# A change to a kernel

A Trainium2 kernel in raw Bass. Each change is traced through the code before it is run; then its result is given, and at the end why.

## The inputs

From the reference program:

~~~python
kernel_name = 'mk_decoder_postln_d1_seqx_r4_689a29'
~~~

The reference program's inputs, by name, type and shape:

~~~text
x: float32 [8, 256, 512]
fside_S2_0: float32 [256]
ctx_2048: float32 [8, 256, 512]
L0_attn_q1_w: float32 [512, 512]
L0_attn_k1_w: float32 [512, 512]
L0_attn_q2_w: float32 [512, 512]
L0_attn_k2_w: float32 [512, 512]
L0_attn_v_w: float32 [512, 512]
L0_attn_o_w: float32 [512, 512]
L0_attn_lambda_param: float32 [16]
L0_xattn_k: float32 [32, 512]
L0_ffn_w1: float32 [1365, 512]
L0_ffn_w3: float32 [1365, 512]
L0_ffn_w2: float32 [512, 1365]
~~~

## The kernel

This version passes the check below. Parts that the changes do not touch are left out, as marked.

~~~python
from contextlib import ExitStack
import numpy as np
import concourse.bass as bass
from concourse import mybir
F32 = mybir.dt.float32
F16 = mybir.dt.float16
I32 = mybir.dt.int32
ALU = mybir.AluOpType
ACT = mybir.ActivationFunctionType
AX = mybir.AxisListType.X
RMAX = bass.bass_isa.ReduceOp.max
RADD = bass.bass_isa.ReduceOp.add
ds = bass.ds
P = 128
B, S, D = 8, 256, 512
H, HD = 16, 32
KC = D // P
SB = S // P
PER_BLK = P // HD
NBLK = H // PER_BLK
FILTERS, CH = 32, 8
HID = 1365
HC = -(-HID // P)
WCOLS = KC * HC * P
EPS = 1e-5
EXP_MASK = 0x7F800000
RSQRT_SEED = 1597463007.0
Y2_SCALE = 1024.0
G_SCALE = 2.0 ** -24
CX, CQ1, CK1, CQ2, CK2, CV, CO, CK, CLAM = range(9)
NMAX = 9
def wait(eng, sem, value):
    if not (isinstance(value, int) and value <= 0):
        eng.wait_ge(sem, value)
def wait_alone(eng, sem, value, passed):
    if not (isinstance(value, int) and value <= 0):
        eng.wait_ge(sem, value)
        if not isinstance(value, int):
            eng.sem_inc(passed, 1)
class Chain:
    def __init__(self, eng, sem, base=0, passed=None):
        self.eng, self.sem, self.base, self.passed, self.n = eng, sem, base, passed, 0
    def then(self, ins):
        self.n += 1
        ins.then_inc(self.sem, 1)
        wait_alone(self.eng, self.sem, self.base + self.n, self.passed)
RSQRT_STEPS = 1 + 1 + 3 * 4
def rsqrt(chain, eng, out, var, tmp, which=slice(None)):
    safe, square = (x[:, which] for x in tmp)
    chain.then(eng.tensor_scalar(safe, var, EPS, None, ALU.add))
    chain.then(eng.tensor_scalar(out.bitcast(I32), safe.bitcast(I32), -0.5, RSQRT_SEED, ALU.mult, ALU.add))
    for _ in range(3):
        chain.then(eng.tensor_tensor(square, out, out, ALU.mult))
# ... lines 54 to 59 stand in the diff
def x_part(k):
    return slice(k * X_PART, (k + 1) * X_PART)
def weight_hi(act, t, staged, i):
    act.activation(t["w"](0, i), staged, ACT.Copy, scale=t["scale"][:, CQ1 + i:CQ1 + i + 1]).then_inc(t["w_hi_ready"], 1)
def weight_lo(dve, t, staged, i):
    dve.wait_ge(t["w_hi_ready"], i + 1)
    dve.scalar_tensor_tensor(out=t["w"](1, i), in0=staged, scalar=t["scale"][:, CQ1 + i:CQ1 + i + 1],
                             in1=t["w"](0, i), op0=ALU.mult, op1=ALU.subtract).then_inc(t["w_lo_ready"], 1)
def prepare(nc, t, d):
    with ExitStack() as ctx:
        sb = lambda name, shape, dt: ctx.enter_context(nc.sbuf_tensor(name, shape, dt))
        sem = lambda name: ctx.enter_context(nc.semaphore(name))
        w_stage = sb("w_stage", [P, EARLY, KC * D], F32)
        staged = lambda i: w_stage[:, i, :] if i < EARLY else t["late_stage"](i)
        x_stage = sb("x_stage", [P, B * KC * S], F32)
        filt = sb("filt", [FILTERS, D + P], F32)
        filt_halves = sb("filt_halves", [FILTERS, 2, D + P], F16)
        lam = sb("lam", [P, H], F32)
        part_max = sb("part_max", [P, NMAX], F32)
        x_max = sb("x_max", [P, X_PIECES], F32)
        maxima = sb("maxima", [P, NMAX], F32)
        pow2 = sb("pow2", [P, NMAX], F32)
        tmp = sb("prep_tmp", [P, 4], F32)
        w_loaded = [sem(f"w_loaded{i}") for i in range(6)]
        x_loaded = [sem(f"x_all_loaded{k}") for k in range(X_PIECES)]
        x_piece = lambda k: slice(k * (B * KC * S // X_PIECES), (k + 1) * (B * KC * S // X_PIECES))
        filt_loaded, lam_loaded = sem("filt_loaded"), sem("lam_loaded")
        max_ready, all_max, scaled = sem("max_ready"), sem("all_max"), sem("scales_ready")
        prep_chain = sem("prep_chain")
        filt_hi_ready, filt_lo_ready, filt_stored = sem("filt_hi_ready"), sem("filt_lo_ready"), sem("filt_stored")
        ident_zero, ident_ready = sem("ident_zero"), sem("ident_ready")
        block = ctx.enter_context(nc.Block())
        @block.sync
        def _(sp):
            sp.dma_start(filt[:], d["filt"]).then_inc(filt_loaded, 16)
            sp.dma_start(lam[:], d["lam"].rearrange("(o h) -> o h", o=1).broadcast_to([P, H])).then_inc(lam_loaded, 16)
            for k in range(X_PIECES):
# ... lines 97 to 104 left out
        def _(pool):
# ... lines 106 to 113 left out
        def _(act):
# ... lines 115 to 121 left out
        def _(dve):
            ch = Chain(dve, prep_chain)
# ... lines 124 to 128 left out
            ch.then(dve.tensor_scalar(part_max[:, CLAM:CLAM + 1], part_max[:, CLAM:CLAM + 1], 1.0, None, ALU.add))
# ... lines 130 to 139 left out
            ch.then(dve.tensor_scalar(pow2[:].bitcast(I32), maxima[:].bitcast(I32), EXP_MASK, None, ALU.bitwise_and))
# ... lines 141 to 147 left out
            ch.then(dve.tensor_tensor(tmp[:, 0:1], un[:, CX:CX + 1], un[:, CX:CX + 1], ALU.mult))
            ch.then(dve.tensor_tensor(tmp[:, 2:3], un[:, CQ1:CQ1 + 1], un[:, CK1:CK1 + 1], ALU.mult))
            ch.then(dve.tensor_tensor(tmp[:, 3:4], un[:, CQ2:CQ2 + 1], un[:, CK2:CK2 + 1], ALU.mult))
            ch.then(dve.tensor_scalar(t["score_scale"][:], tmp[:, 2:4], tmp[:, 0:1], float(HD) ** -0.5, ALU.mult, ALU.mult))
            ch.then(dve.tensor_tensor(tmp[:, 1:2], un[:, CX:CX + 1], un[:, CLAM:CLAM + 1], ALU.mult))
            ch.then(dve.tensor_tensor(tmp[:, 2:3], un[:, CV:CV + 1], un[:, CO:CO + 1], ALU.mult))
            ch.then(dve.tensor_tensor(t["attn_unscale"][:], tmp[:, 1:2], tmp[:, 2:3], ALU.mult))
# ... lines 155 to 175 left out
PIECES = 3 * HC
# ... lines 177 to 189 left out
def attention(nc, t, d):
    with ExitStack() as ctx:
        sb = lambda name, shape, dt: ctx.enter_context(nc.sbuf_tensor(name, shape, dt))
        sem = lambda name: ctx.enter_context(nc.semaphore(name))
# ... lines 194 to 203 left out
        ratio = sb("ratio", [P, 4, SB], F32)
# ... lines 205 to 214 left out
        moments = sb("moments", [P, SB, 2], F32)
        rstd = sb("rstd", [P, SB], F32)
        nt = [sb(f"newton{k}", [P, SB], F32) for k in range(2)]
# ... lines 218 to 234 left out
        rstd_chain, y1_ready, yT_done, yT_ready = sem("rstd_chain"), sem("y1_ready"), sem("yT_done"), sem("yT_ready")
# ... lines 236 to 251 left out
        def steps(eng, step, drain):
# ... lines 253 to 263 left out
        def _(sp):
# ... lines 265 to 270 left out
            def load_ctx(c):
                wait(sp, cmax_done, c - 2)
# ... lines 273 to 335 left out
        def _(pe):
# ... lines 337 to 342 left out
            def step(b, par, now, before):
# ... lines 344 to 346 left out
                for slot in range(H):
                    if now["attend"]:
# ... lines 349 to 351 left out
                        wait(pe, exp_done, b * H + slot - 1)
# ... lines 353 to 357 left out
                    if now["project"] and slot % 2 == 0:
                        blk, w_at = slot // 4, slot % 4
                        wait(pe, qk_lo, n * PAIRS + slot // 2 if now["attend"] else slot // 2 - 3)
# ... lines 361 to 374 left out
                    if now["attend"] and slot == V_SECOND:
                        if now["close"]:
                            wait(pe, yT_ready, m * 2)
# ... lines 378 to 380 left out
                    if now["close"] and slot in O_SLOTS:
                        s = O_SLOTS.index(slot)
# ... lines 383 to 395 left out
                    if now["close"] and slot in YT_SLOTS:
                        k = YT_SLOTS.index(slot)
# ... lines 398 to 410 left out
                    if (at := lagging(b, par, slot, PV_LAG, now)) is not None and at[1] % PER_BLK == PER_BLK - 1:
# ... lines 412 to 415 left out
                        wait(pe, o_whole_ready, q * NBLK + blk)
# ... lines 417 to 427 left out
                    if (at := lagging(b, par, slot, TR_LAG, now)) is not None:
                        q, h, _ = at
                        pe.wait_ge(mix_done, q * H + h + 1)
                        wait(pe, mixedT_ready, q * H + h)
# ... lines 432 to 506 left out
        def _(act):
            def load_scale(name, at):
                reg = act.alloc_register(name)
                act.reg_load(reg, at.bitcast(I32))
# ... lines 511 to 513 left out
            def split_x(n, par, k):
                act.wait_ge(xT_loaded, n * 16)
                wait(act, v_done, (n - 1) * SB)
                act.activation(x_hi[:, par, x_part(k)], xT[:, par, x_part(k)], ACT.Copy, scale=x_scale).then_inc(x_hi_ready, 1)
            def step(b, par, now, before):
                n, m = b + 1, b - 1
                for slot in range(H):
                    if before == PREPARE and slot == 0:
                        act.wait_ge(t["w_lo_ready"], 6)
                    if now["attend"]:
                        act.wait_ge(bias_ready, b * H + slot + 1)
                        wait(act, mix_done, b * H + slot - 3)
# ... lines 526 to 531 left out
                    if (at := lagging(b, par, slot, TR_LAG, now)) is not None:
                        q, h, _ = at
                        act.wait_ge(tr_done, q * H + h + 1)
                        act.copy(mixedT[:, h % PER_BLK, :, :], ps_t[:]).then_inc(mixedT_ready, 1)
                    if now["project"] and slot % 2 == 0:
                        blk, w = slot // 4, slot // 2 % 2
                        act.wait_ge(qk_done, n * PAIRS + slot // 2 + 1)
                        if w == 0:
                            wait(act, stacked, (n * NBLK + blk - 1) * COPIES * 16)
                        act.copy(qk[:, blk % 2, 0:4:2, w, :], pair_sum(slot, now)[:]).then_inc(qk_hi, 1)
                    if (at := lagging(b, par, slot, PV_LAG, now)) is not None and at[1] % PER_BLK == PER_BLK - 1:
                        q, h, _ = at
# ... lines 544 to 546 left out
                    if (at := lagging(b, par, slot, O_HI_LAG, now)) is not None and at[1] % PER_BLK == PER_BLK - 1:
                        q, h, _ = at
# ... lines 549 to 551 left out
                    if now["project"] and slot == V_FIRST:
                        act.wait_ge(v_done, n * SB + 1)
                        wait(act, pv_done, (n - 1) * NBLK)
# ... lines 555 to 558 left out
                    if now["close"] and slot in YT_SLOTS:
                        k = YT_SLOTS.index(slot)
# ... lines 561 to 566 left out
                    if before is None and slot in LATE_HI_SLOTS:
                        i = EARLY + LATE_HI_SLOTS.index(slot)
                        weight_hi(act, t, t["late_stage"](i), i)
                    if now["project"] and slot in X_HI_SLOTS:
                        split_x(n + 1, par, X_HI_SLOTS.index(slot))
# ... lines 572 to 593 left out
        def _(pool):
            def step(b, par, now, before):
                m = b - 1
                for slot in range(H):
                    if (at := lagging(b, par, slot, SPREAD_LAG, now)) is not None and at[1] % PER_BLK == PER_BLK - 1:
                        q, h, _ = at
# ... lines 600 to 606 left out
                    if (at := lagging(b, par, slot, O_LO_LAG, now)) is not None and at[1] % PER_BLK == PER_BLK - 1:
                        q, h, _ = at
# ... lines 609 to 611 left out
                    if now["close"] and slot == STATS_SLOTS[-1]:
                        wait_alone(pool, moments_done, (m + 1) * SB, passed)
                        rsqrt(Chain(pool, rstd_chain, m * RSQRT_STEPS, passed), pool, rstd[:], moments[:, :, 1], nt)
# ... lines 615 to 624 left out
        def _(dve):
# ... lines 626 to 628 left out
            def ctx_scale():
                dve.wait_ge(ctx_all_done, 1)
                ch = Chain(dve, ctx_chain)
                pow2, unscale, scale = ctx_pow2[:, 0:1], ctx_pow2[:, 1:2], t["ctx_scal"][:, 0:1]
                ch.then(dve.tensor_scalar(unscale, ps_g[:, P:P + 1], 1e-30, None, ALU.max))
                ch.then(dve.tensor_scalar(pow2.bitcast(I32), unscale.bitcast(I32), EXP_MASK, None, ALU.bitwise_and))
# ... lines 635 to 639 left out
            def weight_limits():
                mean, limit, scal = t["w_mean"], t["limit"], t["ffn_scal"]
                dve.wait_ge(wall_done, 1)
                ch = Chain(dve, limit_chain)
                ch.then(dve.tensor_scalar(mean[:], ps_p[:, 0, 0:3], float(np.float32(1.0 / (HID * D))), None, ALU.mult))
# ... lines 645 to 650 left out
            def split_x(n, par, k):
                dve.wait_ge(x_hi_ready, n * 2 + k + 1)
                wait(dve, v_done, (n - 1) * SB)
                dve.scalar_tensor_tensor(out=x_lo[:, par, x_part(k)], in0=xT[:, par, x_part(k)], scalar=t["scale"][:, CX:CX + 1],
                                         in1=x_hi[:, par, x_part(k)], op0=ALU.mult, op1=ALU.subtract).then_inc(x_lo_ready, 1)
            def step(b, par, now, before):
                n, m = b + 1, b - 1
                for slot in range(H):
# ... lines 659 to 665 left out
                    if inverse is not None:
                        q, h, _ = inverse
# ... lines 668 to 673 left out
                    if inverse is not None:
                        q, h, _ = inverse
                        dve.wait_ge(inv_done, q * H + h + 1)
                        dve.scalar_tensor_tensor(out=ratio[:, h % 4], in0=sums[:, h % 4, 0], scalar=t["neg_lam"][:, h:h + 1],
# ... lines 678 to 682 left out
                    if (at := lagging(b, par, slot, MIX_LAG, now)) is not None:
                        q, h, _ = at
                        dve.wait_ge(ratio_ready, q * H + h + 1)
                        wait(dve, tr_done, q * H + h - 1)
                        for s in range(SB):
                            ins = dve.scalar_tensor_tensor(out=mixed[:, h % 2, s, :], in0=probs[:, h % 4, 1, s, :], scalar=ratio[:, h % 4, s:s + 1],
                                                           in1=probs[:, h % 4, 0, s, :], op0=ALU.mult, op1=ALU.add)
                        ins.then_inc(mix_done, 1)
                    if (at := lagging(b, par, slot, O_LAG, now)) is not None and at[1] % PER_BLK == PER_BLK - 1:
                        q, h, _ = at
                        blk = h // PER_BLK
                        dve.wait_ge(inv_rows_ready, q * NBLK + blk + 1)
                        wait(dve, o_lo_ready, q * NBLK + blk)
                        dve.scalar_tensor_tensor(out=o_whole[:], in0=ps_o[:, 0:S], scalar=t["scale"][:, CLAM:CLAM + 1], in1=inv_rows[:],
                                                 op0=ALU.mult, op1=ALU.mult).then_inc(o_whole_ready, 1)
                    if now["close"] and slot in STATS_SLOTS:
                        s = STATS_SLOTS.index(slot)
                        dve.wait_ge(resid_done, m * SB + s + 1)
                        dve.bn_stats(stats[:, s, :], resid[:, s, :]).then_inc(stats_done, 1)
                    if now["close"] and slot in RESID_SLOTS:
                        s = RESID_SLOTS.index(slot)
                        dve.wait_ge(proj_done, m * SB + s + 1)
                        if s == 0:
                            dve.wait_ge(rows_loaded, (m + 1) * 16)
                            if isinstance(b, int):
                                wait(dve, y1_ready, m * SB)
                        dve.scalar_tensor_tensor(out=resid[:, s, :], in0=ps_g[:], scalar=t["attn_unscale"][:, 0:1],
                                                 in1=x_rows[:, s, :], op0=ALU.mult, op1=ALU.add).then_inc(resid_done, 1)
                    if now["project"] and slot in SUM_SLOTS:
                        k = SUM_SLOTS.index(slot)
                        dve.wait_ge(chunk_loaded, (n + 1) * 16)
                        dve.tensor_reduce(t["w_sums"][:, ds(n, 1), k:k + 1], w_chunk[:, k:k + 1, :].unsqueeze(1), AX, ALU.add,
                                          apply_absolute_value=True).then_inc(chunk_summed, 1)
                    if now["close"] and slot in STATS_SLOTS:
                        s = STATS_SLOTS.index(slot)
                        wait_alone(dve, stats_done, m * SB + s + 1, passed)
                        dve.bn_aggr(moments[:, s, :], stats[:, s, :]).then_inc(moments_done, 1)
                    if now["close"] and slot in Y1_SLOTS:
                        s = Y1_SLOTS.index(slot)
                        dve.wait_ge(rstd_chain, (m + 1) * RSQRT_STEPS)
                        if isinstance(b, int):
                            wait(dve, yT_done, (m - 1) * 2)
                            wait(dve, y1_stored, (m - 1) * 16)
                        dve.tensor_scalar(y1[:, 1 - par, s, :], resid[:, s, :], moments[:, s, 0:1], rstd[:, s:s + 1],
                                          ALU.subtract, ALU.mult).then_inc(y1_ready, 1)
                    if before is None and slot in LATE_LO_SLOTS:
                        i = EARLY + LATE_LO_SLOTS.index(slot)
                        weight_lo(dve, t, t["late_stage"](i), i)
                    if now["project"] and slot in X_LO_SLOTS:
                        split_x(n + 1, par, X_LO_SLOTS.index(slot))
                    if now == FIRST and slot in CTX_MAX_SLOTS:
                        ctx_maximum(CTX_MAX_SLOTS.index(slot))
# ... lines 735 to 742 left out
                    if now == LAST and slot == WSUM_SLOT:
                        dve.wait_ge(chunk_summed, 3 * B)
                        dve.tensor_reduce(wsum[:], t["w_sums"][:].rearrange("p b k -> p k b"), AX, ALU.add).then_inc(wsum_ready, 1)
                    if now == LAST and slot == LIMIT_SLOT:
                        weight_limits()
            def drain():
                m, last = B - 1, (B - 1) * H
                def mix(h):
                    dve.wait_ge(ratio_ready, last + h + 1)
                    dve.wait_ge(tr_done, last + h - 1)
                    for s in range(SB):
                        ins = dve.scalar_tensor_tensor(out=mixed[:, h % 2, s, :], in0=probs[:, h % 4, 1, s, :], scalar=ratio[:, h % 4, s:s + 1],
                                                       in1=probs[:, h % 4, 0, s, :], op0=ALU.mult, op1=ALU.add)
# ... lines 756 to 764 left out
                mix(14)
                h = H - 1
                dve.wait_ge(exp_done, last + H)
                dve.reciprocal(inv[:, h % (2 * PER_BLK)], sums[:, h % 4]).then_inc(inv_done, 1)
                dve.wait_ge(inv_done, last + H)
                dve.scalar_tensor_tensor(out=ratio[:, h % 4], in0=sums[:, h % 4, 0], scalar=t["neg_lam"][:, h:h + 1],
                                         in1=inv[:, h % (2 * PER_BLK), 1], op0=ALU.mult, op1=ALU.mult).then_inc(ratio_ready, 1)
                mix(15)
                output(2)
                output(3)
                dve.wait_ge(rows_loaded, B * 16)
                dve.wait_ge(y1_ready, m * SB)
                for s in range(SB):
                    dve.wait_ge(proj_done, m * SB + s + 1)
                    src = ps_s[:, 1].rearrange("p a n -> p (a n)") if s == 0 else ps_g[:]
                    dve.scalar_tensor_tensor(out=resid[:, s, :], in0=src, scalar=t["attn_unscale"][:, 0:1],
                                             in1=x_rows[:, s, :], op0=ALU.mult, op1=ALU.add).then_inc(resid_done, 1)
                for s in range(SB):
                    dve.wait_ge(resid_done, m * SB + s + 1)
                    dve.bn_stats(stats[:, s, :], resid[:, s, :]).then_inc(stats_done, 1)
                for s in range(SB):
                    dve.wait_ge(stats_done, m * SB + s + 1)
                    dve.bn_aggr(moments[:, s, :], stats[:, s, :]).then_inc(moments_done, 1)
                dve.wait_ge(moments_done, B * SB)
                rsqrt(Chain(dve, drain_chain), dve, rstd[:], moments[:, :, 1], nt)
                dve.wait_ge(yT_done, (m - 1) * 2)
                dve.wait_ge(y1_stored, (m - 1) * 16)
                for s in range(SB):
                    dve.tensor_scalar(y1[:, 1, s, :], resid[:, s, :], moments[:, s, 0:1], rstd[:, s:s + 1],
                                      ALU.subtract, ALU.mult).then_inc(y1_ready, 1)
            steps(dve, step, drain)
GROUPS = KC * B
PAIRS_B = B // 2
UNITS = FILTERS * PAIRS_B
TOKENS = 2 * CH
ROWS = FILTERS // 2
TILE_UNITS = 4 * PAIRS_B
# ... lines 802 to 812 stand in the diff
        sem = lambda name: ctx.enter_context(nc.semaphore(name))
        ident, ternary, limit, scal, toep, ctx_cols, piece = (
            t[k] for k in ("ident", "ternary", "limit", "ffn_scal", "toep", "ctx_cols", "piece"))
        gate_rows = [rows.rearrange("p (b n) -> p b n", n=D) for rows in t["gate_rows"]]
        toep_loaded, cols_loaded, gate_rows_loaded, piece_loaded = (
            t[k] for k in ("toep_loaded", "cols_loaded", "gate_rows_loaded", "piece_loaded"))
        prod = sb("prod", [P, 2, GROUPS, CH, CH], F32)
        prod_hi = sb("prod_hi", [P, 2, GROUPS, CH, CH], F16)
        prod_lo = sb("prod_lo", [P, 2, GROUPS, CH, CH], F16)
        gated = sb("gated", [P, GATED, D], F32)
        pick = sb("pick", [P, 2, 4 * CH], F32)
        same = sb("same", [P, P // CH], F32)
        skip = sb("skip", [P, ROWS], F32)
        skip_mix = sb("skip_mix", [P, P], F32)
        y1_rows = sb("y1_tok", [P, 2, D], F32)
        ctx_rows = sb("ctx_tok", [P, 2, D], F32)
        gate_in = sb("gate_in", [P, D], F32)
        spread = sb("spread", [P, D], F32)
        stats = sb("stats2", [P, 2, 2, 6], F32)
        moments = sb("moments2", [P, 2, 2, 2], F32)
        rstd = sb("rstd2", [P, 2, 2], F32)
        nt = [sb(f"newton2_{k}", [P, 2, 2], F32) for k in range(2)]
        y2 = sb("y2", [P, Y2_BUFS, 2, D], F32)
        y2_hi = sb("y2_hi", [P, 2, KC, 2 * P], F16)
        y2_lo = sb("y2_lo", [P, 2, KC, 2 * P], F16)
        th = sb("th", [P, 2, S], F32)
        act_h1 = sb("act_h1", [P, 2, S], F32)
        g = sb("g", [P, 2, S], F32)
        g_hi = sb("g_hi", [P, 4, S], F16)
        g_lo = sb("g_lo", [P, 4, S], F16)
        sign = sb("sign", [P, D], F16)
        below = sb("below", [P, 2, D], F16)
        ps_c = ctx.enter_context(nc.psum_tensor("ps_c", [P, 2, D], F32))
        ps_r = ctx.enter_context(nc.psum_tensor("ps_r", [P, D], F32))
        ps_f = ctx.enter_context(nc.psum_tensor("ps_f", [P, D], F32))
        ps_h = ctx.enter_context(nc.psum_tensor("ps_h", [P, 2, 2, S], F32))
        ps_y = ctx.enter_context(nc.psum_tensor("ps_y", [P, 2, D], F32))
        rows_loaded = [sem(f"token_rows_loaded{k}") for k in range(2)]
        skip_loaded, stored = sem("skip_loaded"), sem("stored")
        const_chain = sem("const_chain")
        sign_done, below_done, ternary_done = sem("sign_done"), sem("below_done"), sem("ternary_done")
        prod_ready, hi_ready, lo_ready, conv_done, gated_done, sums_done = (
            sem("prod_ready"), sem("hi_ready"), sem("lo_ready"), sem("conv_done"), sem("gated_done"), sem("sums_done"))
        mix_ready, gate_in_ready, u_done, u_copied, z_ready, y1s_ready = (
            sem("skip_mix_ready"), sem("gate_in_ready"), sem("u_done"), sem("u_copied"), sem("z_ready"), sem("y1s_ready"))
        resid_done, stats_done, moments_done, rstd_chain = sem("resid2_done"), sem("stats2_done"), sem("moments2_done"), sem("rstd2_chain")
        y2_ready, y2T_done, y2_hi_ready, y2_lo_ready = sem("y2_ready"), sem("y2T_done"), sem("y2_hi_ready"), sem("y2_lo_ready")
        h_done, th_ready, h1_ready, g_ready, g_hi_ready, g_lo_ready, y_done = (
            sem("h_done"), sem("th_ready"), sem("h1_ready"), sem("g_ready"), sem("g_hi_ready"), sem("g_lo_ready"), sem("y_done"))
        resid3_done, stats3_done, moments3_done, rstd3_chain, out_ready = (
            sem("resid3_done"), sem("stats3_done"), sem("moments3_done"), sem("rstd3_chain"), sem("out_ready"))
        block = ctx.enter_context(nc.Block())
        y1T = t["y1T"][:].rearrange("p q (c r s) -> p (q c r) s", c=KC // 2, r=2)
        half_groups = GROUPS // 2
        token_rows = lambda src, r: src[:, r * TOKENS:(r + 1) * TOKENS, :]
        def slots(step):
            for period in range(TILES + 3):
                for u in range(TILE_UNITS):
                    step(period, u, period * TILE_UNITS + u)
        def row_half(at, period, u):
            if u not in at:
                return None
            s = at.index(u)
# ... lines 876 to 882 stand in the diff
        @block.sync
        def _(sp):
            def load_toep(h):
                wait(sp, conv_done, (h - TOEP_SLOTS + 1) * PAIRS_B)
                sp.dma_start(toep[:, h % TOEP_SLOTS], d["toeplitz"][h].rearrange("a p n -> p a n")).then_inc(toep_loaded[h % TOEP_SLOTS], 16)
            def load_cols(h):
                wait(sp, prod_ready, 2 * (h - 1))
                sp.dma_start(ctx_cols[h % 2], d["ctxf"][h]).then_inc(cols_loaded[h % 2], 16)
            def load_gate_rows(h):
                wait(sp, gated_done, (h - 1) * PAIRS_B)
                sp.dma_start(t["gate_rows"][h % 2], gate_source(d, h)).then_inc(gate_rows_loaded[h % 2], 16)
            def load_rows(r):
                wait(sp, resid_done, r - 1)
                sp.dma_start(y1_rows[:, r % 2, :], token_rows(d["y1_rows"], r)).then_inc(rows_loaded[r % 2], 16)
                sp.dma_start(ctx_rows[:, r % 2, :], token_rows(d["ctx"], r)).then_inc(rows_loaded[r % 2], 16)
            def load_piece(p):
                wait(sp, ternary_done, p - PIECE_SLOTS + 1)
                c, k = p // 3, p % 3
                sp.dma_start(piece(p), d["wffn"][:, k, c * D:(c + 1) * D]).then_inc(piece_loaded[p % PIECE_SLOTS], 16)
            sp.dma_start(skip[:], d["skip"]).then_inc(skip_loaded, 16)
            load_rows(0)
            def step(period, u, n):
                if n < UNITS and u % PAIRS_B == 0:
                    h = n // PAIRS_B
                    if TOEP_SLOTS <= h + 2 < FILTERS:
                        load_toep(h + 2)
                    if h + 2 < FILTERS:
                        load_cols(h + 2)
                    if 2 <= h + 1 < FILTERS:
                        load_gate_rows(h + 1)
                if n < UNITS and u in W_AT:
                    r = 2 * period + W_AT.index(u) + 1
                    if r < ROWS:
                        load_rows(r)
                if PIECE_SLOTS <= n + PIECE_SLOTS - 1 < PIECES:
                    load_piece(n + PIECE_SLOTS - 1)
                if u == OUT_AT + 1 and 0 <= period - 2 < TILES:
                    k = period - 2
                    for s in range(2):
                        sp.wait_ge(out_ready, 2 * k + s + 1)
                        sp.dma_start(token_rows(d["out"], 2 * k + s), y2[:, k % Y2_BUFS, s, :]).then_inc(stored, 16)
            slots(step)
            sp.wait_ge(stored, 32 * TILES)
        @block.tensor
        def _(pe):
            def conv(n):
                h, bp = n // PAIRS_B, n % PAIRS_B
                if bp == 0:
                    pe.wait_ge(toep_loaded[h % TOEP_SLOTS], 16 * (h // TOEP_SLOTS + 1))
                if bp % 2 == 0:
                    pe.wait_ge(lo_ready, 2 * h + bp // 2 + 1)
                wait(pe, gated_done, n - 1)
                for mb in range(KC):
                    cols = slice(2 * (bp * KC + mb), 2 * (bp * KC + mb) + 2)
                    for x, half in ((prod_hi, 0), (prod_hi, 1), (prod_lo, 0)):
                        ins = pe.matmul(ps_c[:, n % 2, mb * P:D], x[:, h % 2, cols].rearrange("p g i j -> p (g i j)"),
                                        toep[:, h % TOEP_SLOTS, half, 0:D - mb * P],
                                        start=(mb == 0 and x is prod_hi and half == 0), stop=(mb == KC - 1 and x is prod_lo), skip_group_check=True)
                ins.then_inc(conv_done, 1)
            def sum_gated(h):
                if h == 0:
                    pe.wait_ge(const_chain, CONSTS)
                pe.wait_ge(gated_done, (h + 1) * PAIRS_B)
                if h % 2 == 0:
                    wait(pe, resid_done, h // 2)
                for bp in range(PAIRS_B):
                    n = h * PAIRS_B + bp
                    ins = pe.matmul(ps_r[bp * 32:bp * 32 + 32, :], pick[:, h % 2, :], gated[:, n % GATED, :],
                                    start=(h % 2 == 0), stop=(h % 2 == 1), skip_group_check=True)
                ins.then_inc(sums_done, 1)
            def skip_product(r):
                pe.wait_ge(gate_in_ready, r + 1)
                pe.wait_ge(mix_ready, r + 1)
                wait(pe, y2_lo_ready, r - 1)
                pe.matmul(ps_f[:], skip_mix[:], gate_in[:], start=True, stop=True, skip_group_check=True).then_inc(u_done, 1)
            def y2_transposes(r):
                pe.wait_ge(y2_ready, r + 1)
                wait(pe, u_copied, min(r + 2, ROWS))
                wait(pe, y2_lo_ready, r)
                for c in range(KC):
                    ins = pe.matmul(ps_f[:, c * P:c * P + P], y2[:, r // 2 % Y2_BUFS, r % 2, c * P:c * P + P], ident[:],
                                    start=True, stop=True, is_transpose=True, skip_group_check=True)
                ins.then_inc(y2T_done, 1)
            def hidden(k, c):
                n = k * HC + c
# ... lines 968 to 971 left out
                wait(pe, g_ready, n - 1)
# ... lines 973 to 978 left out
            def down(k, c):
                n = k * HC + c
# ... lines 981 to 983 left out
                if c == 0:
                    wait(pe, resid3_done, 2 * k)
                for s in range(2):
                    for half, x in enumerate((g_hi, g_lo)):
                        ins = pe.matmul(ps_y[:, s, :], x[:, n % 4, s * P:s * P + P], ternary[:, c, 2, :],
                                        start=(c == 0 and half == 0), stop=(c == HC - 1 and half == 1), skip_group_check=True)
                    if c == HC - 1:
                        ins.then_inc(y_done, 1)
            def step(period, u, n):
                if n < UNITS:
                    conv(n)
                if u % PAIRS_B == SUM_AT and 0 <= n // PAIRS_B - 1 < FILTERS:
                    sum_gated(n // PAIRS_B - 1)
                if n < UNITS and u in U_AT:
                    skip_product(2 * period + U_AT.index(u))
                if (r := row_half(Y2T_AT, period, u)) is not None:
                    y2_transposes(r)
                if (at := chunk_at(n, DOWN_LAG)) is not None:
# ... lines 1002 to 1006 left out
        def _(act):
            def split(h, half):
                act.wait_ge(prod_ready, 2 * h + half + 1)
                wait(act, conv_done, (h - 1) * PAIRS_B)
                at = slice(half * half_groups, (half + 1) * half_groups)
                act.copy(prod_hi[:, h % 2, at], prod[:, h % 2, at]).then_inc(hi_ready, 1)
            def below_limit(p):
                k = p % 3
                act.wait_ge(piece_loaded[p % PIECE_SLOTS], 16 * (p // PIECE_SLOTS + 1))
                wait(act, below_done, p)
                act.activation(sign[:], piece(p), ACT.Sign, bias=limit[:, 1, k:k + 1], scale=-1.0).then_inc(sign_done, 1)
                act.wait_ge(sign_done, p + 1)
                wait(act, ternary_done, p - 1)
                act.activation(below[:, p % 2, :], sign[:], ACT.Relu).then_inc(below_done, 1)
            def u_copy(r):
                act.wait_ge(u_done, r + 1)
                wait(act, y1s_ready, r)
                act.copy(spread[:], ps_f[:]).then_inc(u_copied, 1)
            def y2_split(r):
                k, s = r // 2, r % 2
                act.wait_ge(y2T_done, r + 1)
                wait(act, h_done, (k - 1) * HC)
                act.activation(y2_hi[:, k % 2, :, s * P:s * P + P], ps_f[:].rearrange("p (c s) -> p c s", c=KC), ACT.Copy,
                               scale=Y2_SCALE).then_inc(y2_hi_ready, 1)
            def tanh(k, c):
                n = k * HC + c
                act.wait_ge(h_done, n + 1)
                wait(act, h1_ready, n - 1)
                act.activation(th[:, n % 2, :], ps_h[:, n % 2, 0, :], ACT.Tanh, scale=tanh_scale).then_inc(th_ready, 1)
            def g_split(k, c):
                n = k * HC + c
                act.wait_ge(g_ready, n + 1)
                act.copy(g_hi[:, n % 4, :], g[:, n % 2, :]).then_inc(g_hi_ready, 1)
            def step(period, u, n):
                if (at := chunk_at(n, 1)) is not None:
                    g_split(*at)
                if (r := row_half(Y2_HI_AT, period, u)) is not None:
                    y2_split(r)
                if n < UNITS and u in U_COPY_AT:
                    u_copy(2 * period + U_COPY_AT.index(u))
                if n < PIECES:
                    below_limit(n)
                if u % PAIRS_B < 2 and n // PAIRS_B + 1 < FILTERS:
                    split(n // PAIRS_B + 1, u % PAIRS_B)
                if (at := chunk_at(n, 0)) is not None:
                    tanh(*at)
            split(0, 0)
            split(0, 1)
            tanh_scale = act.alloc_register("tanh_scale")
            act.reg_load(tanh_scale, scal[0:1, 0:1].bitcast(I32))
            slots(step)
        @block.gpsimd
        def _(pool):
            def low(h, half):
                pool.wait_ge(hi_ready, 2 * h + half + 1)
                wait(pool, conv_done, (h - 1) * PAIRS_B)
                at = slice(half * half_groups, (half + 1) * half_groups)
                pool.tensor_tensor(prod_lo[:, h % 2, at], prod[:, h % 2, at], prod_hi[:, h % 2, at], ALU.subtract).then_inc(lo_ready, 1)
            def skip_input(r):
                wait(pool, u_done, r)
                pool.tensor_scalar(skip_mix[:].rearrange("p (g i) -> p g i", i=CH), same[:].unsqueeze(2).broadcast_to([P, P // CH, CH]),
                                   skip[:, r:r + 1], None, ALU.mult).then_inc(mix_ready, 1)
                pool.wait_ge(rows_loaded[r % 2], 32 * (r // 2 + 1))
                pool.tensor_tensor(gate_in[:], y1_rows[:, r % 2, :], ctx_rows[:, r % 2, :], ALU.mult).then_inc(gate_in_ready, 1)
            def skip_gate(r):
                pool.wait_ge(u_copied, r + 1)
                pool.tensor_tensor(spread[:], spread[:], ctx_rows[:, r % 2, :], ALU.mult).then_inc(z_ready, 1)
            def add_skip(r):
                pool.wait_ge(z_ready, r + 1)
                pool.tensor_tensor(y1_rows[:, r % 2, :], y1_rows[:, r % 2, :], spread[:], ALU.add).then_inc(y1s_ready, 1)
# ... lines 1077 to 1093 stand in the diff
                    add_skip(2 * period + Y1S_AT.index(u))
                if u % PAIRS_B < 2 and n // PAIRS_B + 1 < FILTERS:
                    low(n // PAIRS_B + 1, u % PAIRS_B)
            low(0, 0)
            low(0, 1)
            pool.wait_ge(const_chain, CONSTS)
            pool.wait_ge(skip_loaded, 16)
            slots(step)
        @block.vector
        def _(dve):
            def product(h, half):
                wait(dve, lo_ready, 2 * (h - 2) + half + 1)
                dve.wait_ge(cols_loaded[h % 2], 16 * (h // 2 + 1))
                at = slice(half * half_groups, (half + 1) * half_groups)
                cols = ctx_cols[h % 2].rearrange("p (g j) -> p g j", j=CH)[:, at]
                dve.tensor_tensor(prod[:, h % 2, at], y1T[:, at, h * CH:(h + 1) * CH].unsqueeze(3).broadcast_to([P, half_groups, CH, CH]),
                                  cols.unsqueeze(2).broadcast_to([P, half_groups, CH, CH]), ALU.mult).then_inc(prod_ready, 1)
            def gate(n):
                h, bp = n // PAIRS_B, n % PAIRS_B
                dve.wait_ge(conv_done, n + 1)
                if bp == 0:
                    dve.wait_ge(gate_rows_loaded[h % 2], 16 * (h // 2 + 1))
                if n >= GATED:
                    dve.wait_ge(sums_done, (n - GATED) // PAIRS_B + 1)
                dve.tensor_tensor(gated[:, n % GATED, :], ps_c[:, n % 2, :], gate_rows[h % 2][:, bp, :], ALU.mult).then_inc(gated_done, 1)
            def ternary_of(p):
                c, k = p // 3, p % 3
                dve.wait_ge(below_done, p + 1)
                dve.scalar_tensor_tensor(out=ternary[:, c, k, :], in0=piece(p), scalar=limit[:, 0, k:k + 1],
                                         in1=below[:, p % 2, :], op0=ALU.is_gt, op1=ALU.subtract).then_inc(ternary_done, 1)
            def resid2_of(r):
                k, s = r // 2, r % 2
                dve.wait_ge(sums_done, 2 * r + 2)
                dve.wait_ge(y1s_ready, r + 1)
                wait(dve, y2T_done, r + 1 - 2 * Y2_BUFS)
                wait(dve, stored, 32 * (k + 1 - Y2_BUFS))
                dve.scalar_tensor_tensor(out=y2[:, k % Y2_BUFS, s, :], in0=ps_r[:], scalar=t["conv_unscale"][:, 0:1], in1=y1_rows[:, s, :],
                                         op0=ALU.mult, op1=ALU.add).then_inc(resid_done, 1)
                dve.wait_ge(resid_done, r + 1)
                dve.bn_stats(stats[:, 0, s, :], y2[:, k % Y2_BUFS, s, :]).then_inc(stats_done, 1)
                dve.wait_ge(stats_done, r + 1)
# ... lines 1135 to 1141 stand in the diff
                k, s = r // 2, r % 2
                dve.wait_ge(y2_hi_ready, r + 1)
                at = (slice(None), k % 2, slice(None), slice(s * P, s * P + P))
                dve.scalar_tensor_tensor(out=y2_lo[at], in0=ps_f[:].rearrange("p (c s) -> p c s", c=KC), scalar=Y2_SCALE,
                                         in1=y2_hi[at], op0=ALU.mult, op1=ALU.subtract).then_inc(y2_lo_ready, 1)
            def act_of(k, c):
                n = k * HC + c
                dve.wait_ge(th_ready, n + 1)
                dve.scalar_tensor_tensor(out=act_h1[:, n % 2, :], in0=th[:, n % 2, :], scalar=1.0, in1=ps_h[:, n % 2, 0, :],
                                         op0=ALU.add, op1=ALU.mult).then_inc(h1_ready, 1)
            def g_low(k, c):
                n = k * HC + c
                dve.wait_ge(g_hi_ready, n + 1)
                dve.tensor_tensor(g_lo[:, n % 4, :], g[:, n % 2, :], g_hi[:, n % 4, :], ALU.subtract).then_inc(g_lo_ready, 1)
            def g_of(k, c):
                n = k * HC + c
                dve.wait_ge(h1_ready, n + 1)
                dve.scalar_tensor_tensor(out=g[:, n % 2, :], in0=act_h1[:, n % 2, :], scalar=G_SCALE, in1=ps_h[:, n % 2, 1, :],
                                         op0=ALU.mult, op1=ALU.mult).then_inc(g_ready, 1)
            def resid3_of(k):
                for s in range(2):
                    dve.wait_ge(y_done, 2 * k + s + 1)
                    dve.scalar_tensor_tensor(out=y2[:, k % Y2_BUFS, s, :], in0=ps_y[:, s, :], scalar=scal[:, 1:2], in1=y2[:, k % Y2_BUFS, s, :],
                                             op0=ALU.mult, op1=ALU.add).then_inc(resid3_done, 1)
            def stats3_of(k):
# ... lines 1167 to 1178 stand in the diff
                if 0 <= n - 1 < UNITS:
                    gate(n - 1)
                if u % PAIRS_B < 2 and n // PAIRS_B + 1 < FILTERS:
                    product(n // PAIRS_B + 1, u % PAIRS_B)
                if (at := chunk_at(n, 1)) is not None:
                    g_low(*at)
                if (r := row_half(Y2_LO_AT, period, u)) is not None:
                    y2_split(r)
                if (r := row_half(RESID_AT, period, u)) is not None:
                    resid2_of(r)
                if (r := row_half(Y2_AT, period, u)) is not None:
                    y2_of(r)
                if 0 <= n - TERNARY_LAG < PIECES:
                    ternary_of(n - TERNARY_LAG)
                if 2 <= period < TILES + 2 and u == RESID3_AT:
                    resid3_of(period - 2)
                if 2 <= period < TILES + 2 and u == RESID3_AT + 1:
                    stats3_of(period - 2)
                if 2 <= period < TILES + 2 and u == OUT_AT:
                    out_of(period - 2)
                if (at := chunk_at(n, 0)) is not None:
                    act_of(*at)
                    g_of(*at)
            product(0, 0)
            product(0, 1)
            ch = Chain(dve, const_chain)
            ch.then(dve.memset(pick[:], 0.0))
            for f in range(2):
                ch.then(dve.tensor_reduce(pick[:, f, :].rearrange("p (b f j) -> p b f j", b=2, f=2)[:, :, f, :],
                                          ident[:].rearrange("p (b i j) -> p b j i", b=2, i=CH), AX, ALU.add))
            ch.then(dve.tensor_reduce(same[:], ident[:].rearrange("p (g i) -> p g i", i=CH), AX, ALU.add))
            slots(step)
CONSTS = 4
def build(nc, d):
    t = {}
    with ExitStack() as ctx:
# ... lines 1215 to 1259 left out
def kernel(x, fside_S2_0, ctx_2048, L0_attn_q1_w, L0_attn_k1_w, L0_attn_q2_w, L0_attn_k2_w, L0_attn_v_w, L0_attn_o_w,
# ... lines 1261 to 1271 left out
    w1, w3 = (chunks(pad(f(w).T, HC * P, 1)).reshape(P, KC, HC, P).transpose(0, 2, 1, 3).reshape(P, WCOLS) for w in (L0_ffn_w1, L0_ffn_w3))
    w2 = chunks(pad(f(L0_ffn_w2).T, HC * P, 0)).reshape(P, WCOLS)
# ... lines 1274 to 1289 left out
~~~

## The check

Each version is built for the chip and then run in the instruction-level simulator with its race detector on. The run must end, and the outputs must be finite and agree with the reference within bounds. A version can fail by a data race, a semaphore race, a deadlock, NaN or inf, wrong values, a read of memory that it has not written, or a refusal by the build. The simulator fills memory that was never written with NaN and refuses most reads of bytes that still belong to an earlier tile. The race detector takes semaphore waits and drains, with what follows from them, as order. Queue order serves between TensorE's matmuls and transposes, except in the row-tile case below; on another engine it does not order a compute instruction's write after an earlier compute instruction's read, whatever the distance. It also counts as data races, when nothing orders them, two engines on one PSUM bank and 32-partition quadrant, reads included; two matmuls from different row tiles of one tiling mode into one bank and quadrant; and two Pool instructions in which different Q7 cores both read or both write the same 16 partitions, the cores being counted from each operand's start partition. A wait on an engine's compute instruction covers its earlier compute instructions. Most reads of SBUF or PSUM bytes last written under another tensor's name are refused, padding included.

## Change 1, to the kernel above

~~~diff
--- before.py
+++ after.py
@@ -54,6 +54,15 @@
         chain.then(eng.tensor_tensor(square, square, safe, ALU.mult))
         chain.then(eng.tensor_scalar(square, square, -0.5, 1.5, ALU.mult, ALU.add))
         chain.then(eng.tensor_tensor(out, out, square, ALU.mult))
+ROOT_STEPS = 2 + 3 * 2
+ROOT_SEED = RSQRT_SEED - float(2 ** 22 + 2 ** 30)
+def root_column(chain, eng, out, var, tmp):
+    neg_half, ratio = tmp
+    chain.then(eng.tensor_scalar(neg_half, var, EPS, -0.5, ALU.add, ALU.mult))
+    chain.then(eng.tensor_scalar(out.bitcast(I32), neg_half.bitcast(I32), -0.5, ROOT_SEED, ALU.mult, ALU.add))
+    for _ in range(3):
+        chain.then(eng.tensor_scalar(ratio, out, out, neg_half, ALU.mult, ALU.mult))
+        chain.then(eng.tensor_scalar(out, ratio, 1.5, out, ALU.add, ALU.mult))
 EARLY = 4
 X_PIECES = 4
 X_PART = KC * S // 2
@@ -802,11 +811,11 @@
 TILES = FILTERS // 4
 GATED = 6
 Y2_BUFS = 3
-HID_AT, DOWN_LAG = 5, 2
+HID_AT, HID_SLOTS, DOWN_LAG = 7, 13, 2
 TERNARY_LAG = 1
-W_AT, U_AT, U_COPY_AT, Z_AT, Y1S_AT = (1, 9), (2, 10), (3, 11), (4, 12), (5, 13)
-RESID_AT, Y2_AT, Y2T_AT, Y2_HI_AT, Y2_LO_AT = (10, 2), (12, 4), (13, 5), (13, 5), (14, 5)
-SUM_AT, RESID3_AT, OUT_AT = 1, 7, 11
+W_AT, U_AT, U_COPY_AT, Z_AT, Y1S_AT = (2, 10), (4, 12), (4, 12), (6, 14), (7, 15)
+RESID_AT, Y2_AT, Y2T_AT, Y2_HI_AT, Y2_LO_AT = (10, 2), (12, 4), (13, 5), (13, 5), (14, 6)
+SUM_AT, RESID3_AT, OUT_AT = 1, 5, 9
 def convolution_feed_forward(nc, t, d):
     with ExitStack() as ctx:
         sb = lambda name, shape, dt: ctx.enter_context(nc.sbuf_tensor(name, shape, dt))
@@ -876,7 +885,7 @@
             r = 2 * period + s if at[0] < at[1] else 2 * (period - s) + s
             return r if 0 <= r < ROWS else None
         def chunk_slot(k, c):
-            return (k + 1) * TILE_UNITS + HID_AT + (c * TILE_UNITS // HC if k < TILES - 1 else c)
+            return (k + 1) * TILE_UNITS + HID_AT + (c * HID_SLOTS // HC if k < TILES - 1 else c)
         chunk_of = {chunk_slot(k, c): (k, c) for k in range(TILES) for c in range(HC)}
         def chunk_at(n, lag):
             return chunk_of.get(n - lag)
@@ -1077,17 +1086,18 @@
             def norm2(r):
                 pool.wait_ge(moments_done, r + 1)
                 s = r % 2
-                rsqrt(Chain(pool, rstd_chain, r * RSQRT_STEPS), pool, rstd[:, 0, s:s + 1], moments[:, 0, s, 1:2], [x[:, 0, s:s + 1] for x in nt])
+                root_column(Chain(pool, rstd_chain, r * ROOT_STEPS), pool, rstd[:, 0, s:s + 1], moments[:, 0, s, 1:2], [x[:, 0, s:s + 1] for x in nt])
             def norm3(k):
-                pool.wait_ge(moments3_done, 2 * k + 2)
-                rsqrt(Chain(pool, rstd3_chain, k * RSQRT_STEPS), pool, rstd[:, 1], moments[:, 1, :, 1], [x[:, 1] for x in nt])
+                for s in range(2):
+                    pool.wait_ge(moments3_done, 2 * k + s + 1)
+                    root_column(Chain(pool, rstd3_chain, (2 * k + s) * ROOT_STEPS), pool, rstd[:, 1, s:s + 1], moments[:, 1, s, 1:2], [x[:, 1, s:s + 1] for x in nt])
             def step(period, u, n):
+                if n < UNITS and u in W_AT:
+                    skip_input(2 * period + W_AT.index(u))
                 if (r := row_half(RESID_AT, period, u)) is not None:
                     norm2(r)
                 if u == RESID3_AT + 2 and 2 <= period < TILES + 2:
                     norm3(period - 2)
-                if n < UNITS and u in W_AT:
-                    skip_input(2 * period + W_AT.index(u))
                 if n < UNITS and u in Z_AT:
                     skip_gate(2 * period + Z_AT.index(u))
                 if n < UNITS and u in Y1S_AT:
@@ -1135,7 +1145,7 @@
                 dve.bn_aggr(moments[:, 0, s, :], stats[:, 0, s, :]).then_inc(moments_done, 1)
             def y2_of(r):
                 k, s = r // 2, r % 2
-                dve.wait_ge(rstd_chain, (r + 1) * RSQRT_STEPS)
+                dve.wait_ge(rstd_chain, (r + 1) * ROOT_STEPS)
                 dve.tensor_scalar(y2[:, k % Y2_BUFS, s, :], y2[:, k % Y2_BUFS, s, :], moments[:, 0, s, 0:1], rstd[:, 0, s:s + 1],
                                   ALU.subtract, ALU.mult).then_inc(y2_ready, 1)
             def y2_split(r):
@@ -1167,12 +1177,11 @@
                 for s in range(2):
                     dve.wait_ge(resid3_done, 2 * k + s + 1)
                     dve.bn_stats(stats[:, 1, s, :], y2[:, k % Y2_BUFS, s, :]).then_inc(stats3_done, 1)
-                for s in range(2):
                     dve.wait_ge(stats3_done, 2 * k + s + 1)
                     dve.bn_aggr(moments[:, 1, s, :], stats[:, 1, s, :]).then_inc(moments3_done, 1)
             def out_of(k):
-                dve.wait_ge(rstd3_chain, (k + 1) * RSQRT_STEPS)
                 for s in range(2):
+                    dve.wait_ge(rstd3_chain, (2 * k + s + 1) * ROOT_STEPS)
                     dve.tensor_scalar(y2[:, k % Y2_BUFS, s, :], y2[:, k % Y2_BUFS, s, :], moments[:, 1, s, 0:1], rstd[:, 1, s:s + 1],
                                       ALU.subtract, ALU.mult).then_inc(out_ready, 1)
             def step(period, u, n):
~~~

### Trace

**Step 1, the hunks.**
- `root_column`, `ROOT_STEPS`, `ROOT_SEED` are added: a `[P,1]` inverse root on Pool with pointer scalars.
- Slot constants: `HID_AT` 5→7, new `HID_SLOTS` 13, W/U/U_COPY/Z/Y1S slots later, `Y2_LO_AT` second entry 5→6, `RESID3_AT` 7→5, `OUT_AT` 11→9. They place work on `ps_f`, `ps_h`, `ps_y`, `y2` and on the semaphores `resid_done`, `stored`, `out_ready`.
- `chunk_slot` spreads by 13 slots in place of 16.
- `norm2` and `norm3` use `root_column`; `norm3` goes column by column. `skip_input` moves ahead of `norm2` in Pool's step.
- `y2_of` and `out_of` wait for the new counts; `stats3_of` merges two loops.

**Step 2, arithmetic of `root_column`.** The first op gives -(v+EPS)/2. Let b be the bits of v+EPS. Halving takes off 2^23 and the sign bit makes the int32 value b - 2^23 - 2^31. Times -0.5 this is -b/2 + 2^22 + 2^30, and `ROOT_SEED` takes off exactly 2^22 + 2^30. The seed is `RSQRT_SEED` - b/2, as before. Then `ratio` = -0.5·v·y², and `(ratio + 1.5) * out` is the Newton step. Three rounds suffice for fp32. In the last op `out` is both pointer scalar and output, one element per partition, read before it is written. The two pointer scalars are both fp32 `[P,1]` in SBUF, so they share a dtype.

**Step 3, counts.** The ops number 1 + 1 + 3·2 = 8 = `ROOT_STEPS`. `norm2(r)` runs from 8r to 8r+8 and `y2_of` waits (r+1)·8. `norm3(k)` column s ends at (2k+s+1)·8, which `out_of` waits for. Each `then` waits for its own increment, so Pool's read-after-write pairs are ordered. Can `norm3(k+1)` overwrite `rstd[:, 1, s]` under a read by `out_of(k)`? It waits for `moments3_done` 2(k+1)+s+1, raised by a DVE instruction later than `out_of(k)`, so it cannot. The merged `stats3_of` loop has each `bn_aggr` behind its own `stats3_done` wait, and that wait also covers the DVE's earlier reads of `moments`.

**Step 4, chunk slots.** `TILE_UNITS` is 16 and HC is 11. The values c·13//11 are 0,1,2,3,4,5,7,8,9,10,11, all distinct. Tile k runs from u=7 of period k+1 to u=2 of period k+2. The last `down`, lag 2, is at u=4, and `resid3_of` at u=5 follows it. For k=7 the chunks end at n=145 and `down` at 147, which is u=3 of period 9, also before u=5. The next tile's first `down` at u=9 waits for `resid3_done` of u=5. `hidden(k,0)` at u=7 comes after `y2_split` on the DVE at u=6. The lines of `hidden` that wait are left out in part; the slots agree with any wait on both halves. The last ternary piece of chunk 10 is made at n=33, and `hidden(0,10)` is at n=34.

**Step 5, `ps_f` alternation.** PE in period p: `skip_product(2p)` u=4, transposes of row 2p-1 u=5, `skip_product(2p+1)` u=12, transposes of 2p u=13. Transposes of 2p-1 wait for `u_copied` 2p+1, met by ACT's copy of row 2p at u=4. `skip_product(2p+1)` waits for `y2_lo_ready` 2p, from u=6. `skip_product(2p)` waits for 2p-1, from u=14 one period back. For r=15 the value is min(17,16)=16. PE, ACT and DVE therefore take turns on the bank and no cycle arises.

**Step 6, Pool's order.** At u=2 `skip_input(2p)` now precedes `norm2(2p-1)`. It waits for `u_done` 2p (u=12, earlier period) and for `load_rows(2p)`, which SP issues after `resid_done` 2p-1 (DVE u=10, earlier period). Neither depends on `norm2(2p-1)`. At u=10 `skip_input(2p+1)` needs `skip_product(2p)` from u=4 and rows loaded after `resid2_of(2p-1)` at u=2. No deadlock is found. `skip_gate` at 6/14 and `add_skip` at 7/15 come after `u_copy` at 4/12 and before `resid2_of` at 10/2.

**Step 7, `stored` against the earlier `OUT_AT`.** `resid2_of` has `wait(dve, stored, 32 * (k + 1 - Y2_BUFS))`. It first matters at k=3: in period 3, u=10, it waits for 32, the stores of tile 0. The DVE now runs `out_of(1)` at u=9, ahead of that wait; formerly it ran at u=11, behind it. SP stores tile 1 at u = `OUT_AT + 1` = 10. Can tile 1's increments arrive before the wait is passed? In the same SP step `u in W_AT` comes first: r = 2·3+1+1 = 8, and `load_rows(8)` does `wait(sp, resid_done, 7)`. That needs `resid2_of(6)`, the very instruction behind the wait for 32. So SP holds tile 1's store back until the wait is passed. The same closes k=4, 5, 6 (rows 10, 12, 14).

**Step 8, the last trip of that guard.** In period 7, u=10, r = 2·7+2 = 16, and `if r < ROWS` with ROWS=16 is false. No `load_rows` runs, so no wait for `resid_done` 15 is made. What else holds SP? `load_gate_rows(31)` at u=8 waits for `gated_done` 120, made by the DVE at u=8. `load_rows(15)` at u=2 waits for `resid_done` 14. Pieces have ended. SP goes straight to `sp.wait_ge(out_ready, 11)`, met by `out_of(5)` at DVE u=9, and issues tile 5's store with +16 on `stored`.
The DVE then reaches `resid2_of(14)` at u=10 and waits for `stored` 32·5 = 160, meant as tiles 0 to 4. Its last earlier wait on `stored` was for 128 in period 6. Tile 4's two stores, issued in period 6, have been awaited by nobody. Tile 4's and tile 5's DMAs may be in flight together on one semaphore, and the Trainium skill's DMA page states that a later DMA's engine increments can fill such a count before the earlier has landed. The value 160 can be met by different increments.

**Step 9, consequence and rest.** Behind this wait, `resid2_of(14)` writes `y2[:, 1, 0, :]` (7%3=1), which tile 4's store (4%3=1) may still be reading. The data hazard exists only through the ambiguous count. `resid2_of(15)` waits for the same 160. SP's final wait for 256 takes all increments and is sound. In the old order `out_of(5)` at u=11 stood behind the wait on the DVE, so the increments were ordered after it.

**Step 10, weighing.** Arithmetic, counts, banks and slot order hold. The one fault is the unguarded `stored` wait in period 7, where tile 5's increments are unordered with it on every schedule. The forecast is a semaphore race.

Verdict before the run: it fails with a semaphore race (chance of passing: 7 in 100).

### Result

The version failed with a semaphore race.

~~~text
SemaphoreRace: DVE (I-16398) waits for semaphore $192 stored >= 160, which can be met by SP (I-9162) (incremented it to 144), SP (I-9164) (incremented it to 160) and also by SP (I-9189) (incremented it to 176), SP (I-9191) (incremented it to 192): on hardware the wait may pass after either.
~~~

## Trying a fix

Step 8 found this: `resid2_of(14)` waits for `stored` >= 160, counting tile 4's increments to 144 and 160, while tile 5's increments to 176 and 192 are unordered with it. The repair here is to hold SP's store in period 7, where `load_rows(16)` is absent, until that wait has passed.

~~~diff
--- before.py
+++ after.py
@@ -928,4 +928,5 @@
                 if u == OUT_AT + 1 and 0 <= period - 2 < TILES:
                     k = period - 2
+                    sp.wait_ge(resid_done, min(2 * period + 1, ROWS))
                     for s in range(2):
                         sp.wait_ge(out_ready, 2 * k + s + 1)
~~~

In period 7 SP now waits for `resid_done` 15, raised behind the DVE's wait for 160, so tile 5's increments follow it. The second wait for 160, in `resid2_of(15)`, counts increments already ordered before tile 5's. Periods 2 to 6 already made this wait in `load_rows`, and later ones ask for 16. Row 14 needs only tiles 0 to 4 stored and earlier loads, so no cycle is seen. A hidden value error at the end remains possible. Chance of passing: 90 in 100.

The patched version passed the check.

The run confirms that period 7 was the one open place and that no second fault that the check can see lay behind it; the patched version was not run on a chip. The patch cures the fault by making explicit the order that `load_rows` gave in periods 2 to 6. It gives up one overlap, tile 5's stores ahead of `resid2_of(14)`, and keeps every line of the change. The printed code shows no other place to mend.

## Why change 1 failed

The rule is in the Trainium skill's DMA page: with two DMAs in flight on one semaphore, the later one's increments can fill the earlier one's count. Before change 1, `OUT_AT` at 11 put `out_of(5)` behind the wait of `resid2_of(14)` at u=10. On a chip `y2[:, 1, 0, :]` could be overwritten under tile 4's store; this was not run, and it is likely rare, as that store starts about a period earlier.

The trace in hindsight. Step 8 decided it, with step 7 showing what the earlier periods had and period 7 lacked.

One false detail in step 8: "Its last earlier wait on `stored` was for 128 in period 6." `resid2_of(13)` waits for 128 again in period 7 at u=2. The value is right, so the finding stands.

Step 4 leaned on left-out lines of `hidden`. That is settled as far as the patched version, which keeps these slots, goes. The same pass supports steps 2, 3, 5 and 6 in the simulator: arithmetic, counts, `ps_f` turns and Pool's order.

To carry over. When a producer slot moves ahead of a wait on a DMA semaphore that its stores increment, check for every trip that the next store is issued either after that wait has passed or after the increments that the wait counts have landed, especially on the last trip, where a guard such as `if r < ROWS` drops an incidental ordering wait.
